# A change to a kernel

A Trainium2 kernel in Tile for eight cores. Each change is traced through the code before it is run; then its result is given, and at the end why.

## The inputs

From the reference program:

~~~python
kernel_name = 'mk_conv_seq_d2_conv_nchw96_r2_13c71b'
~~~

The reference program's inputs, by name, type and shape, before any split over the cores:

~~~text
x: bfloat16 [16, 48, 32, 32]
L0_conv_fc1_w: bfloat16 [48, 48]
L0_conv_fc1_b: bfloat16 [48]
L0_conv_fc1_s: bfloat16 [48]
L0_conv_fc1_t: bfloat16 [48]
L0_conv_ew: bfloat16 [96, 96]
L0_conv_eb: bfloat16 [96]
L0_conv_es: bfloat16 [96]
L0_conv_et: bfloat16 [96]
L0_conv_fc2_w: bfloat16 [48, 96]
L0_conv_fc2_b: bfloat16 [48]
L0_conv_fc2_s: bfloat16 [48]
L0_conv_fc2_t: bfloat16 [48]
L1_conv_w_f: bfloat16 [192, 96, 3, 3]
L1_conv_b_f: bfloat16 [192]
L1_conv_w_b: bfloat16 [192, 96, 3, 3]
L1_conv_b_b: bfloat16 [192]
L1_conv_w_proj: bfloat16 [48, 96]
L1_conv_gamma: bfloat16 [48]
L1_conv_beta: bfloat16 [48]
~~~

## The kernel

This version passes the check below.

~~~python
from contextlib import ExitStack
import numpy as np
from concourse import mybir
import concourse.bass as bass
F32 = mybir.dt.float32
BF = mybir.dt.bfloat16
U32 = mybir.dt.uint32
U16 = mybir.dt.uint16
AF = mybir.ActivationFunctionType
OP = mybir.AluOpType
AX = mybir.AxisListType
def input_shard_spec():
    return {"x": (("core_a", "core_b", "hbm"), None, None, None)}
def _consts():
    p = np.arange(128)
    eye = np.eye(128, dtype=np.float32)
    off = {}
    cols = []
    n = 0
    def put(name, a):
        nonlocal n
        off[name] = (n, n + a.shape[1])
        cols.append(a.astype(np.float32))
        n += a.shape[1]
    put("I", eye)
    put("IH", 0.5 * eye)
    put("IQ", 0.25 * eye)
    i2 = (p[:, None] % 64 == np.arange(64)[None]).astype(np.float32)
    put("NEG", -64.0 * i2)
    put("I2", i2)
    put("BO", -0.5 * (p[:, None] // 64 == p[None] // 64))
    put("MK", np.repeat((p[:, None] % 8 == np.arange(8)[None]).astype(np.float32), 64, axis=1))
    sel = np.zeros((128, 8, 128), np.float32)
    for q in range(128):
        sel[q, (q % 64) // 8, (q // 64) * 64:(q // 64) * 64 + 64] = 1
    nA = n
    put("SEL", sel.reshape(128, 1024))
    r = np.zeros((128, 2, 128), np.float32)
    r[np.arange(48), 0, np.arange(48)] = 1
    r[np.arange(48), 1, 64 + np.arange(48)] = 1
    put("R", r.reshape(128, 256))
    cb = np.concatenate(cols, 1)
    import ml_dtypes
    cb = cb.astype(ml_dtypes.bfloat16)
    cmb = ((p[:, None] % 64 == p[None] % 64) & (p[:, None] % 64 < 48)) / 16.0
    cf = np.concatenate([eye, (p % 64)[:, None], cmb], 1).astype(np.float32)
    return cb, off, cf, nA
def kernel(tc, ins, outs):
    nc = tc.nc
    out = outs[0][:, :, :, :]
    pe, act, dve, pool, sp = nc.tensor, nc.scalar, nc.vector, nc.gpsimd, nc.sync
    ET = mybir.EngineType
    cbn, off, cfn, nA = _consts()
    cbd = nc.inline_tensor(cbn, "kcb")
    cfd = nc.inline_tensor(cfn, "kcf")
    idd = [nc.dram_tensor("idx_scratch%d" % i, (2, 4096), BF) for i in range(2)]
    ins = {k: v[tuple(slice(None) for _ in v.shape)] for k, v in ins.items()}
    x = ins["x"]
    with tc.tile_pool(name="c", bufs=1) as cp, tc.tile_pool(name="w", bufs=2) as wp, \
            tc.tile_pool(name="za", bufs=2, space=bass.MemoryType.PSUM) as zap, \
            tc.tile_pool(name="zb", bufs=2, space=bass.MemoryType.PSUM) as zbp, \
            tc.tile_pool(name="pw", bufs=1, space=bass.MemoryType.PSUM) as pw_pool, \
            tc.tile_pool(name="ps", bufs=3, space=bass.MemoryType.PSUM) as pp, \
            tc.manual_schedule(engines={ET.PE, ET.Activation, ET.DVE, ET.Pool, ET.SP}):
        def ps(name):
            return pp.tile([128, 512], F32, name=name, tag="w")
        def psa(name):
            return zap.tile([128, 512], F32, name=name, tag="za")
        def psb(name):
            return zbp.tile([128, 512], F32, name=name, tag="zb")
        act.preload_act_table_set("sqrt_and_others")
        dm = cp.tile([128, 512], BF, name="dm")
        dve.memset(dm[:], 0.0)
        x2 = cp.tile([96, 2, 32, 32], BF, name="x2")
        xs = x.rearrange("b c h w -> c b (h w)")
        act.dma_start(out=x2[0:48].rearrange("c b h w -> c b (h w)"), in_=xs)
        act.dma_start(out=x2[48:96].rearrange("c b h w -> c b (h w)"), in_=xs)
        cb = cp.tile([128, cbn.shape[1]], BF, name="cb")
        fw = cp.tile([48, 48], BF, name="fw")
        cf = cp.tile([128, cfn.shape[1]], F32, name="cf")
        prm = {}
        def pcol(name, key, rows, n):
            t_ = cp.tile([128, 1], BF, name="prm_" + name)
            prm[name] = t_
            if len(rows) == 2:
                dve.memset(t_[:], 0.0)
            for r0 in rows:
                sp.dma_start(out=t_[r0:r0 + n], in_=ins[key].unsqueeze(1))
        x1 = cp.tile([128, 32, 2, 34], BF, name="x1")
        hs = cp.tile([128, 32, 2, 34], BF, name="hs")
        WX = cp.tile([128, 3, 4, 128], BF, name="WX")
        WH = cp.tile([128, 3, 4, 128], BF, name="WH")
        BT = cp.tile([128, 2, 8, 96], BF, name="BT")
        WcT = cp.tile([98, 2, 96], BF, name="WcT")
        xw = cp.tile([98, 2, 8, 2, 64], BF, name="xw")
        F = cp.tile([96, 2, 128], BF, name="F")
        PJ = cp.tile([128, 2, 128], BF, name="PJ")
        xn = cp.tile([128, 2, 8, 48], F32, name="xn")
        ysb = cp.tile([128, 4, 2, 4, 32], BF, name="ysb")
        xg = cp.tile([128, 4, 2, 4, 32], BF, name="xg")
        ally = cp.tile([128, 8, 4, 256], BF, name="ally")
        allx = cp.tile([128, 8, 1024], BF, name="allx")
        alls = cp.tile([128, 8, 2], F32, name="alls")
        wpj = cp.tile([48, 128], BF, name="wpj")
        snd = cp.tile([128, 2], F32, name="snd")
        mh = cp.tile([128, 1], F32, name="mh")
        sp.dma_start(out=fw[:], in_=ins["L0_conv_fc1_w"])
        pcol("fs", "L0_conv_fc1_s", (0,), 48)
        pcol("fb", "L0_conv_fc1_b", (0,), 48)
        pcol("ft", "L0_conv_fc1_t", (0,), 48)
        sp.dma_start(out=cb[:, 0:384], in_=cbd[:, 0:384])
        sp.dma_start(out=cf[:], in_=cfd[:])
        sp.dma_start(out=cb[:, 384:nA], in_=cbd[:, 384:nA])
        ewt = cp.tile([96, 96], BF, name="ewt")
        sp.dma_start(out=ewt[:], in_=ins["L0_conv_ew"])
        pcol("es", "L0_conv_es", (0,), 96)
        pcol("eb", "L0_conv_eb", (0,), 96)
        pcol("et", "L0_conv_et", (0,), 96)
        sp.dma_start(out=cb[:, nA:], in_=cbd[:, nA:])
        f2w = cp.tile([48, 96], BF, name="f2w")
        sp.dma_start(out=f2w[:], in_=ins["L0_conv_fc2_w"])
        pcol("s2", "L0_conv_fc2_s", (0, 64), 48)
        pcol("b2", "L0_conv_fc2_b", (0, 64), 48)
        pcol("t2", "L0_conv_fc2_t", (0, 64), 48)
        dve.memset(wpj[:], 0.0)
        sp.dma_start(out=wpj[:].rearrange("o (d c) -> o d c", d=2)[:, :, 0:48],
                     in_=ins["L1_conv_w_proj"].rearrange("o (d c) -> o d c", d=2))
        pcol("ga", "L1_conv_gamma", (0, 64), 48)
        pcol("be", "L1_conv_beta", (0, 64), 48)
        def C(name, rows=slice(None)):
            a, b = off[name]
            return cb[rows, a:b]
        def P(name, n=128):
            return prm[name][0:n]
        I = C("I")
        IF = cf[:, 0:128]
        jcol = cf[:, 128:129]
        CMB = cf[:, 129:257]
        warm = pw_pool.tile([128, 512], F32, name="warm")
        def dummy(k=1, n=208):
            for _ in range(k):
                pe.matmul(warm[:, 0:n], lhsT=dm[:, 0:128], rhs=dm[:, 0:n], start=True, stop=True)
        whl = cp.tile([96, 3, 98], BF, name="whl")
        Ts = [None] * 33
        Ts[0] = wp.tile([112, 4, 64], F32, name="T", bufs=3)
        dve.memset(whl[:, 1, 96:98], 0.0)
        dve.memset(Ts[0][:, 3], 0.0)
        dve.memset(snd[:], 0.0)
        dve.memset(mh[:], 1e-5)
        pool.memset(xw[96:98].rearrange("p a b c d -> p (a b c d)").bitcast(U32), 0x3F803F80)
        pool.memset(F[:].rearrange("p a b -> p (a b)").bitcast(U32), 0)
        pool.memset(PJ[:].rearrange("p a b -> p (a b)").bitcast(U32), 0)
        wraw = cp.tile([128, 4 * 864], BF, name="wraw")
        for d, k in enumerate(("L1_conv_w_f", "L1_conv_w_b")):
            src = ins[k].rearrange("(g o) i a b -> o g (i a b)", g=4)
            dst = wraw[:].rearrange("p (g f) -> p g f", g=4)
            pool.dma_start(out=dst[64 * d:64 * d + 48], in_=src)
        def pads(t_):
            v_ = t_[:].rearrange("p s b w -> p (s b) w")
            pool.memset(v_[0:128, :, 0:34:33], 0.0)
        dummy(k=22)
        x2v = x2[:].rearrange("c b (wr r) (wc k) -> c b wr r wc k", wr=4, wc=4)
        WR = [(0, 3), (1, 2)]
        def xwcopy(hf, w, fn):
            for b in range(2):
                o_ = xw[0:96, hf, 4 * b:4 * b + 4, w, :].rearrange("p q (r k) -> p r q k", r=8)
                fn(o_, x2v[:, b, WR[hf][w]])
        xwcopy(0, 0, dve.tensor_copy)
        xwcopy(0, 1, act.copy)
        xwcopy(1, 0, pool.tensor_copy)
        xwcopy(1, 1, pool.tensor_copy)
        pls = {}
        def lstm_mm(i):
            xh, kw = divmod(i, 3)
            pl = psa("pl")
            for g in range(4):
                o0 = g * 864 + xh * 432
                sc = ("IH" if g != 2 else "I") if xh == 0 else ("IQ" if g != 2 else "IH")
                for d in range(2):
                    r = slice(64 * d, 64 * d + 48)
                    src = wraw[r, o0:o0 + 432].rearrange("p (i k) -> p i k", k=9)[:, :, 3 + kw]
                    pe.matmul(pl[r, g * 48:g * 48 + 48], lhsT=src, rhs=C(sc)[r, 64 * d:64 * d + 48], start=True, stop=True)
            pls[i] = pl
        def lstm_ev(i):
            xh, kw = divmod(i, 3)
            Wd = (WX, WH)[xh]
            plv = pls[i][:, 0:192].rearrange("p (g o) -> p g o", g=4)
            act.copy(Wd[0:48, kw, :, 0:48], plv[0:48])
            act.copy(Wd[64:112, kw, :, 64:112], plv[64:112])
        weffb = cp.tile([48, 49], F32, name="weffb")
        dve.tensor_scalar(weffb[:, 0:48], fw[:], P("fs", 48), None, OP.mult)
        dve.tensor_scalar(weffb[:, 48:49], P("fb", 48), P("fs", 48), P("ft", 48), OP.mult, OP.add)
        whm = cp.tile([48, 98], BF, name="whm")
        dve.tensor_copy(whm[:, 0:48], weffb[:, 0:48])
        dve.tensor_copy(whm[:, 96:97], weffb[:, 48:49])
        dve.tensor_tensor(whm[:, 48:96], weffb[:, 0:48], whm[:, 0:48], OP.subtract)
        dve.tensor_tensor(whm[:, 97:98], weffb[:, 48:49], whm[:, 96:97], OP.subtract)
        pw = ps("pw")
        pe.matmul(pw[0:98, 0:48], lhsT=whm[:], rhs=I[0:48, 0:48], start=True, stop=True)
        W1T = cp.tile([98, 48], BF, name="W1T")
        act.copy(W1T[:], pw[0:98, 0:48])
        dve.memset(WX[:], 0.0)
        for d, k in enumerate(("L1_conv_b_f", "L1_conv_b_b")):
            bsrc = ins[k].rearrange("(u g o) -> u g o", u=1, g=4)
            sp.dma_start(out=WX[48:49, 1, :, 64 * d:64 * d + 48], in_=bsrc)
            sp.dma_start(out=WX[49:50, 1, 2, 64 * d:64 * d + 48], in_=bsrc[:, 2])
        def pair_ap(hf, p, k=98):
            return xw[0:k, hf, p].rearrange("p w n -> p (w n)")
        ss = cp.tile([128, 2, 8], F32, name="ss")
        mx = cp.tile([128, 2, 8], F32, name="mx")
        rn = cp.tile([128, 2, 8], F32, name="rn")
        sqv = cp.tile([128, 2, 8], F32, name="sqv")
        nods, sqs, Dqs, xnTs, Gs = [], [], [], [], [[], []]
        for hf in range(2):
            nd = ps("nd")
            ndv = nd[:, 0:384].rearrange("p (q c) -> p q c", q=8)
            for p in range(8):
                pe.matmul(ndv[:, p], lhsT=pair_ap(hf, p), rhs=W1T[:], start=(p == 0), stop=True, skip_group_check=True)
            nods.append(ndv)
        for hf in range(2):
            sq = wp.tile([128, 384], F32, name="sq")
            act.activation(sq[:], nods[hf], AF.Square)
            sqs.append(sq)
        def norms(hf):
            dve.tensor_reduce(ss[:, hf], sqs[hf][:].rearrange("p (q c) -> p q c", q=8), AX.X, OP.add)
            dve.tensor_scalar(mx[:, hf], ss[:, hf], 1e-24, None, OP.max)
            dve.tensor_scalar(sqv[:, hf], ss[:, hf], 1e24, 1.0, OP.mult, OP.min)
            act.activation(mx[:, hf], mx[:, hf], AF.Sqrt)
            Dq = wp.tile([128, 8, 64], BF, name="Dq")
            pool.tensor_tensor(Dq[:], C("I2").unsqueeze(1).to_broadcast([128, 8, 64]),
                               sqv[:, hf].unsqueeze(2).to_broadcast([128, 8, 64]), OP.mult)
            Dqs.append(Dq)
        def normalize(hf):
            dve.reciprocal(rn[:, hf], mx[:, hf])
            for j in range(2):
                q = slice(4 * j, 4 * j + 4)
                dve.tensor_tensor(xn[:, hf, q], nods[hf][:, q], rn[:, hf, q].unsqueeze(2).to_broadcast([128, 4, 48]), OP.mult)
        def transp(hf, js=(0, 1)):
            if len(xnTs) <= hf:
                xnTs.append([[wp.tile([128, 4, 64], F32, name="xnT%d%d" % (j, w)) for w in range(2)] for j in range(2)])
            xnT = xnTs[hf]
            for j in js:
                pts = [(psa, psb)[j]("pt") for w in range(2)]
                for p in range(4):
                    for w in range(2):
                        r = slice(64 * w, 64 * w + 64)
                        ptv = pts[w][:, 0:256].rearrange("p (q n) -> p q n", q=4)
                        pe.matmul(ptv[64 * w:64 * w + 48, p], lhsT=xn[r, hf, 4 * j + p, :], rhs=IF[r, r], start=True, stop=True)
                for w in range(2):
                    r = slice(64 * w, 64 * w + 48)
                    (act.copy if w == 0 or hf == 1 else dve.tensor_copy)(
                        xnT[j][w][r], pts[w][r, 0:256].rearrange("p (q n) -> p q n", q=4))
        def gram_pre(hf, j):
            G = (psb if (hf, j) == (1, 1) else ps)("G")
            Gv = G[:, 0:256].rearrange("p (q m) -> p q m", q=4)
            pe.matmul(Gv, lhsT=I, rhs=C("NEG").unsqueeze(1).to_broadcast([128, 4, 64]), start=True, stop=False, skip_group_check=True)
            Gs[hf].append(Gv)
        def gram_dq(hf, j):
            pe.matmul(Gs[hf][j], lhsT=C("BO"), rhs=Dqs[hf][:, 4 * j:4 * j + 4], start=False, stop=False, skip_group_check=True)
        def gram(hf, j):
            for p in range(4):
                for w in range(2):
                    a = xnTs[hf][j][w][64 * w:64 * w + 48, p]
                    pe.matmul(Gs[hf][j][64 * w:64 * w + 64, p], lhsT=a, rhs=a, start=False, stop=True, skip_group_check=True)
        esb = cp.tile([96, 1], F32, name="esb")
        pe1 = psa("pe1")
        eT = cp.tile([48, 3, 96], F32, name="eT")
        wc = cp.tile([96, 3, 49], F32, name="wc")
        bA = cp.tile([96, 1], F32, name="bA")
        for j in range(2):
            pe.matmul(pe1[0:48, j * 96:j * 96 + 96], lhsT=ewt[:, 48 * j:48 * j + 48], rhs=I[0:96, 0:96], start=True, stop=True)
        norms(0)
        act.copy(eT[:, 2], pe1[0:48, 0:96])
        act.copy(eT[:, 1], pe1[0:48, 96:192])
        gram_pre(0, 0)
        dummy(k=8)
        esf = cp.tile([96, 1], F32, name="esf")
        normalize(0)
        dve.tensor_tensor(eT[:, 0], eT[:, 2], eT[:, 1], OP.subtract)
        norms(1)
        pool.tensor_copy(esf[:], P("es", 96))
        pool.tensor_scalar(esb[:], P("eb", 96), P("es", 96), P("et", 96), OP.mult, OP.add)
        dummy(k=4)
        transp(0, (0,))
        transp(0, (1,))
        normalize(1)
        pe2 = psa("pe2")
        for j in range(3):
            pe.matmul(pe2[0:96, 49 * j:49 * j + 49], lhsT=eT[:, j], rhs=weffb[:], start=True, stop=True)
        gram_dq(0, 0)
        dummy(k=2)
        gram(0, 0)
        gram_pre(0, 1)
        gram_dq(0, 1)
        gram(0, 1)
        act.activation(wc[:].rearrange("p a b -> p (a b)"), pe2[0:96, 0:147], AF.Identity, scale=esf[:])
        act.preload_act_table_set("gelu_and_others")
        pool.tensor_copy(whl[:, :, 0:48], wc[:, :, 0:48])
        pool.tensor_tensor(whl[:, :, 48:96], wc[:, :, 0:48], whl[:, :, 0:48], OP.subtract)
        pool.tensor_tensor(bA[:], wc[:, 2, 48:49], esb[:], OP.add)
        for j in (0,):
            pool.tensor_copy(whl[:, j, 96:97], bA[:])
            pool.tensor_tensor(whl[:, j, 97:98], bA[:], whl[:, j, 96:97], OP.subtract)
        pool.memset(x1[32:64].rearrange("p a b c -> p (a b c)").bitcast(U32), 0x3F003F00)
        pads(x1)
        ibs, v8s, i8s = [], [], []
        OH1 = cp.tile([128, 8, 512], BF, name="OH1")
        idxB = cp.tile([128, 2, 8, 512], BF, name="idxB")
        Ds = [None, None]
        idxTs = [None, None]
        for hf in range(2):
            v8s.append(cp.tile([128, 8, 8], F32, name="v8_%d" % hf))
            i8s.append(cp.tile([128, 8, 8], U32, name="i8_%d" % hf))
        def topk(hf, p, lag=1):
            if p < 8:
                dve.max(v8s[hf][:, p], Gs[hf][p // 4][:, p % 4])
            if p >= lag:
                dve.max_index(i8s[hf][:, p - lag], v8s[hf][:, p - lag], Gs[hf][(p - lag) // 4][:, (p - lag) % 4])
        def indices(hf):
            ib = wp.tile([128, 64], BF, name="ib")
            dve.tensor_copy(ib[:], i8s[hf][:].rearrange("p a b -> p (a b)"))
            pi = (psa, ps)[hf]("pi")
            for w in range(2):
                r = slice(64 * w, 64 * w + 64)
                pe.matmul(pi[r, 0:64], lhsT=ib[r, :], rhs=I[r, r], start=True, stop=True)
            idxT = wp.tile([128, 64], BF, name="idxT")
            (dve.tensor_copy if hf == 0 else act.copy)(idxT[:], pi[:, 0:64])
            sp.dma_start(out=idd[hf][:, :].rearrange("w (q n) -> (w q) n", n=64), in_=idxT[:])
            idxTs[hf] = idxT
        def idx_bcast(hf, p0, p1):
            for w in range(2):
                srcd = idd[hf][w:w + 1, 512 * p0:512 * p1].to_broadcast([64, 512 * (p1 - p0)])
                sp.dma_start(out=idxB[64 * w:64 * w + 64, hf, p0:p1].rearrange("p a b -> p (a b)"), in_=srcd)
        def make_D(hf):
            D = wp.tile([128, 8, 64], BF, name="D")
            dve.tensor_tensor(D[:], idxTs[hf][:].unsqueeze(1).to_broadcast([128, 8, 64]),
                              C("MK").rearrange("p (a b) -> p a b", a=8), OP.mult)
            Ds[hf] = D
        pf = [None]
        def fc2_weights():
            f2s = cp.tile([48, 96], BF, name="f2s")
            pool.tensor_scalar(f2s[:], f2w[:], P("s2", 48), None, OP.mult)
            pf = psa("pf")
            pe.matmul(pf[0:96, 0:48], lhsT=f2s[:], rhs=I[0:48, 0:48], start=True, stop=True)
            act.copy(F[:, 0, 0:48], pf[0:96, 0:48])
            act.copy(F[:, 1, 64:112], pf[0:96, 0:48])
        be2 = cp.tile([112, 1], F32, name="be2")
        def proj_weights():
            pj = ps("pj")
            pe.matmul(pj[:, 0:48], lhsT=wpj[:], rhs=C("IH")[0:48, 0:48], start=True, stop=True)
            act.copy(PJ[0:48, 0, 0:48], pj[0:48, 0:48])
            act.copy(PJ[64:112, 0, 64:112], pj[64:112, 0:48])
            act.copy(PJ[0:48, 1, 64:112], pj[0:48, 0:48])
            act.copy(PJ[64:112, 1, 0:48], pj[64:112, 0:48])
        for p in range(10):
            topk(0, p, 2)
        pool.memset(WH[:].rearrange("p a b c -> p (a b c)").bitcast(U32), 0)
        pads(hs)
        pool.memset(ysb[96:128].rearrange("p a b c d -> p (a b c d)").bitcast(U32), 0)
        dummy(k=2)
        transp(1)
        pe3 = psa("pe3")
        for j in range(2):
            pe.matmul(pe3[0:98, 96 * j:96 * j + 96], lhsT=whl[:, j], rhs=I[0:96, 0:96], start=True, stop=True)
        act.copy(WcT[:], pe3[0:98, 0:192].rearrange("p (a b) -> p a b", a=2))
        for j in range(2):
            gram_pre(1, j)
            gram_dq(1, j)
            gram(1, j)
        def half_ops(hf, modes):
            ops = []
            st = {}
            def add(eng, cost, fn, *a):
                ops.append((eng, cost, fn, a))
            hm = wp.tile([96, 8, 2, 64], BF, name="hm")
            hmT = wp.tile([128, 8, 96], BF, name="hmT")
            bts = {}
            def bt_mm(q):
                pb = (psa, ps)[hf]("pbt")
                for p in range(4):
                    pe.matmul(pb[:, p * 96:p * 96 + 96], lhsT=pair_ap(hf, 4 * q + p, 96), rhs=WcT[0:96, 1], start=True, stop=True)
                bts[q] = pb
            def bt_ev(q):
                act.copy(BT[:, hf, 4 * q:4 * q + 4], bts[q][:, 0:384].rearrange("p (a b) -> p a b", a=4))
            def oh_mm(p):
                pb = (psa, ps)[hf]("pbc")
                pe.matmul(pb[:], lhsT=C("SEL")[:, 128 * p:128 * p + 128], rhs=Ds[hf][:].rearrange("p a b -> p (a b)"), start=True, stop=True)
                st["pbc", p] = pb
            def oh_ev(p):
                if modes[p] == "P":
                    OH = wp.tile([128, 512], BF, name="OH", bufs=4)
                    dve.tensor_scalar(OH[:], st["pbc", p][:], jcol, None, OP.is_equal)
                elif modes[p] == "S":
                    OH = wp.tile([128, 512], BF, name="OH", bufs=4)
                    dve.tensor_scalar(OH[:], idxB[:, hf, p], jcol, None, OP.is_equal)
                else:
                    OH = OH1[:, p]
                    pool.tensor_scalar(OH, idxB[:, hf, p], jcol, None, OP.is_equal)
                st["OH", p] = OH
            def pgv(p, h):
                if ("pg", p, h) not in st:
                    ns = 5 - h
                    st["pg", p, h] = ps("pg")[:, 0:96 * ns].rearrange("p (s o) -> p s o", s=ns)
                return st["pg", p, h]
            def a_mm(p, h):
                pe.matmul(pgv(p, h), lhsT=pair_ap(hf, p), rhs=WcT[:, 0].unsqueeze(1).to_broadcast([98, 5 - h, 96]),
                          start=(h == 0), stop=True, skip_group_check=True)
            def g_mm(p, h):
                o_ = pgv(p, h)
                for k in range(5 - h):
                    for w in range(2):
                        r = slice(64 * w, 64 * w + 64)
                        kk = 4 * h + k
                        lhs = C("I2")[r] if k == 4 else st["OH", p][r, 64 * kk:64 * kk + 64]
                        pe.matmul(o_[r, k], lhsT=lhs, rhs=BT[r, hf, p], start=(h == 1 and k == 0), stop=True, skip_group_check=True)
            def pair_mm(p):
                a_mm(p, 0)
                g_mm(p, 0)
                g_mm(p, 1)
                a_mm(p, 1)
            def gelu(p, h):
                if p % 2 == 0 and h == 0:
                    st["gl", p // 2] = wp.tile([128, 2, 9, 96], BF, name="gl")
                act.activation(st["gl", p // 2][:, p % 2, (0, 5)[h]:(5, 9)[h]], st["pg", p, h], AF.Gelu)
            def tree(p0, n, lvl):
                gl = st["gl", p0 // 2][:, p0 % 2:p0 % 2 + n]
                o_ = hmT[:, p0:p0 + n]
                if lvl == 0:
                    t1 = st["t1"] = wp.tile([128, n, 4, 96], BF, name="t1_%d" % n)
                    dve.tensor_tensor(t1[:], gl[:, :, 0:4], gl[:, :, 5:9], OP.max)
                elif lvl == 1:
                    t1 = st["t1"]
                    t2 = st["t2"] = wp.tile([128, n, 2, 96], BF, name="t2_%d" % n)
                    dve.tensor_tensor(t2[:], t1[:, :, 0:2], t1[:, :, 2:4], OP.max)
                elif lvl == 2:
                    t2 = st["t2"]
                    dve.tensor_tensor(o_, t2[:, :, 0], t2[:, :, 1], OP.max)
                else:
                    dve.tensor_tensor(o_, o_, gl[:, :, 4], OP.max)
            def hm_mm(b, p0=0, p1=4):
                st["hp", b, p0] = hp = (psb if hf == 0 else ps)("hp")
                for p in range(p0, p1):
                    pe.matmul(hp[0:96, 128 * p:128 * p + 128], lhsT=hmT[:, 4 * b + p], rhs=I, start=(p == p0), stop=True, skip_group_check=True)
            def hm_ev(b, p0=0, p1=4):
                act.copy(hm[:, 4 * b + p0:4 * b + p1], st["hp", b, p0][0:96, 128 * p0:128 * p1].rearrange("p (a w n) -> p a w n", a=p1 - p0, w=2))
            def fc2(sw, b, kk=None):
                qs = slice(4 * b, 4 * b + 4)
                for k in (range(2) if kk is None else (kk,)):
                    w = k ^ sw
                    if b == 0:
                        st["po", sw, k] = (psa if hf == 0 and sw == 0 else ps)("po")
                    o_ = st["po", sw, k][:, 256 * b:256 * b + 256].rearrange("p (q n) -> p q n", q=4)
                    pe.matmul(o_, lhsT=C("R")[0:48, 128 * k:128 * k + 128],
                              rhs=xw[0:48, hf, qs, w], start=(b == 0), stop=False, skip_group_check=True)
                    pe.matmul(o_, lhsT=F[:, k], rhs=hm[:, qs, w], start=False, stop=True, skip_group_check=True)
            def fc2_ev(sw, k, b, h=None):
                wr = WR[hf][k ^ sw]
                rows = slice(64 * k, 64 * k + 48)
                src = st["po", sw, k][rows, 256 * b:256 * b + 256].rearrange("p (q r k) -> p r q k", q=4, r=8)
                if k == 0:
                    dst = x1[rows, 8 * wr:8 * wr + 8, b, 1:33]
                else:
                    s0 = 31 - 8 * wr
                    dst = x1[rows, s0 - 7:s0 + 1, b, 1:33]
                    src = src[:, ::-1]
                dst = dst.rearrange("p r (q k) -> p r q k", q=4)
                if h is not None:
                    dst, src = dst[:, 4 * h:4 * h + 4], src[:, 4 * h:4 * h + 4]
                if k == 0:
                    act.activation(dst, src, AF.Identity, bias=be2[rows])
                else:
                    dve.tensor_scalar(dst, src, be2[rows], None, OP.add)
            return locals()
        def run(ops):
            for eng, cost, fn, a in ops:
                fn(*a)
        H0 = half_ops(0, "PPPPSSSS")
        H1 = half_ops(1, "SSSSSSSS")
        H = H0
        indices(0)
        idx_bcast(0, 4, 8)
        make_D(0)
        for q in range(2):
            H["bt_mm"](q)
            H["bt_ev"](q)
        for i in range(3):
            lstm_mm(i)
            lstm_ev(i)
        for p in (0, 1):
            H["oh_mm"](p)
        H["oh_ev"](0)
        H["oh_ev"](1)
        for p in range(10):
            topk(1, p, 2)
        indices(1)
        idx_bcast(1, 0, 8)
        H["a_mm"](0, 0)
        for p in range(8):
            H["g_mm"](p, 0)
            H["gelu"](p, 0)
            H["g_mm"](p, 1)
            H["a_mm"](p, 1)
            H["gelu"](p, 1)
            if p + 2 < 4:
                H["oh_mm"](p + 2)
            if p + 1 < 8:
                H["a_mm"](p + 1, 0)
            if p + 2 < 8:
                H["oh_ev"](p + 2)
            if p in (1, 3, 5):
                for l in range(4):
                    H["tree"](p - 1, 2, l)
            if p in (2, 3, 4):
                lstm_mm(p + 1)
                lstm_ev(p + 1)
            if p == 4:
                fc2_weights()
                dve.tensor_scalar(be2[:], P("b2", 112), P("s2", 112), P("t2", 112), OP.mult, OP.add)
            if p in (5, 6):
                H1["bt_mm"](p - 5)
                H1["bt_ev"](p - 5)
            if p == 6:
                for l in range(4):
                    H["tree"](p, 1, l)
                H["hm_mm"](0)
                H["hm_ev"](0)
            if p == 7:
                H["fc2"](0, 0)
                for k in range(2):
                    H["fc2_ev"](0, k, 0)
                for l in range(4):
                    H["tree"](p, 1, l)
                H1["oh_ev"](0)
                H1["oh_ev"](1)
                H["hm_mm"](1, 0, 3)
                H["hm_ev"](1, 0, 3)
        dummy(k=8)
        H["hm_mm"](1, 3, 4)
        H["hm_ev"](1, 3, 4)
        H["fc2"](0, 1)
        for h in range(2):
            for k in range(2):
                H["fc2_ev"](0, k, 1, h)
        peq = [[] for _ in range(40)]
        slB = [[] for _ in range(40)]
        slA = [[] for _ in range(40)]
        late = [[] for _ in range(40)]
        def H1f(name, *a):
            return lambda: H1[name](*a)
        for p in range(8):
            t = p
            peq[t] += [H1f("pair_mm", p)]
            slB[t] += [H1f("gelu", p, 0)]
            slA[t] += [H1f("gelu", p, 1)]
            if p + 2 < 8:
                slB[t] += [H1f("oh_ev", p + 2)]
            if p in (2, 4, 6):
                slA[t] += [H1f("tree", p - 2, 2, 0), H1f("tree", p - 2, 2, 1)]
                slA[t + 1] += [H1f("tree", p - 2, 2, 2), H1f("tree", p - 2, 2, 3)]
        peq[7] += [H1f("hm_mm", 0)]
        slA[7] += [H1f("hm_ev", 0)]
        for i, (Hh, k) in enumerate(((H1, 0), (H1, 1), (H0, 0), (H0, 1))):
            tt = 9 + i
            for b in range(2):
                late[tt] += [lambda Hh=Hh, k=k, b=b: Hh["fc2"](1, b, k)]
            for b in range(2):
                late[tt] += [lambda Hh=Hh, k=k, b=b: Hh["fc2_ev"](1, k, b)]
        endq = [H1f("tree", 6, 2, l) for l in range(4)]
        endq += [lambda: dummy(k=6)]
        endq += [H1f("fc2", 0, 0), H1f("fc2_ev", 0, 0, 0), H1f("fc2_ev", 0, 1, 0), H1f("hm_mm", 1), H1f("hm_ev", 1),
                 H1f("fc2", 0, 1), H1f("fc2_ev", 0, 0, 1), H1f("fc2_ev", 0, 1, 1)]
        st6 = cp.tile([112, 4, 6], F32, name="st6")
        yp = None
        yq = warm[:, 256:512]
        BW = "p (b w) -> p b w"
        GORD = "figo"
        GW = {"i": 0, "f": 1, "g": 2, "o": 3}
        za = {}
        zb = {}
        def xpart(u, part):
            if part == 0:
                za[u] = zap.tile([128, 2, 3, 64], F32, name="za", tag="za")
            elif u % 4 == 0:
                zb[u // 4] = zbp.tile([128, 8, 64], F32, name="zb", tag="zb")
            for gi in ((0, 1), (2, 3))[part]:
                if gi < 3:
                    o_ = za[u][:, :, gi]
                    st_ = gi == 0
                else:
                    o_ = zb[u // 4][:, 2 * (u % 4):2 * (u % 4) + 2]
                    st_ = u % 4 == 0
                for kw in (1, 0, 2):
                    pe.matmul(o_.rearrange("p s (b w) -> p s b w", b=2), lhsT=WX[0:112, kw, GW[GORD[gi]]],
                              rhs=x1[0:112, 2 * u:2 * u + 2, :, kw:kw + 32], start=(kw == 1 and st_), stop=False, skip_group_check=True)
        def proj(t):
            nonlocal yp
            s = t - 16
            if s % 4 == 0:
                yp = ps("yp")
            ymm(yp[:, 64 * (s % 4):64 * (s % 4) + 64], t)
        def ymm(dst, t):
            yv = dst.rearrange("p (b w) -> p b w", b=2)
            pe.matmul(yv, lhsT=PJ[0:112, 0], rhs=hs[0:112, t, :, 1:33], start=True, stop=False, skip_group_check=True)
            pe.matmul(yv, lhsT=PJ[0:112, 1], rhs=hs[0:112, 31 - t, :, 1:33], start=False, stop=True, skip_group_check=True)
        def yevac(c, d):
            src = yp[:, 0:256].rearrange("p (s b w) -> p b s w", s=4, b=2)
            if d == 0:
                act.copy(ysb[0:64, c], src[0:64])
            else:
                act.copy(ysb[64:112, c], src[64:112, :, ::-1])
        def ybn(c, bn):
            dve.bn_stats(st6[:, c], bn[0:112, 0:256])
        ccx = ExitStack()
        cc = None
        def ysend(c):
            cc.remote_dma_broadcast_einops(ally[0:64, :, c], ysb[0:64, c].rearrange("p b s w -> p (b s w)"), remote_sem=cc.sems[c], repeat="R p f -> S p R f")
            cc.remote_dma_broadcast_einops(ally[64:128, :, 3 - c], ysb[64:128, c].rearrange("p b s w -> p (b s w)"), remote_sem=cc.sems[c], repeat="R p f -> S p R f")
        TS = 8
        zf = {}
        zo2 = {}
        def xpart2(c, u, part):
            bs = slice(c, c + 1)
            if part == 0:
                zf[c, u] = (zap.tile([128, 2, 3, 32], F32, name="za", tag="za") if c == 0
                            else pp.tile([128, 2, 3, 32], F32, name="za", tag="w"))
                for kw in (1, 0, 2):
                    for gi in range(3):
                        pe.matmul(zf[c, u][:, :, gi], lhsT=WX[0:112, kw, GW[GORD[gi]]], rhs=x1[0:112, 2 * u:2 * u + 2, c, kw:kw + 32],
                                  start=(kw == 1 and gi == 0), stop=False, skip_group_check=True)
            else:
                new = u in (4, 12)
                if new:
                    zo2[c, (u - 4) // 8] = zbp.tile([128, 16, 32], F32, name="zb", tag="zb")
                o_ = zo2[c, (u - 4) // 8][:, 2 * ((u - 4) % 8):2 * ((u - 4) % 8) + 2]
                for kw in (1, 0, 2):
                    pe.matmul(o_, lhsT=WX[0:112, kw, GW["o"]], rhs=x1[0:112, 2 * u:2 * u + 2, c, kw:kw + 32],
                              start=(kw == 1 and new), stop=False, skip_group_check=True)
        def hpart(c, t):
            u = t // 2
            z = zf[c, u][:, t % 2]
            zo = zo2[c, (u - 4) // 8][:, t - 8 - 16 * ((u - 4) // 8)]
            for gi in range(4):
                for kw in range(3):
                    pe.matmul(z[:, gi] if gi < 3 else zo, lhsT=WH[0:112, kw, GW[GORD[gi]]], rhs=hs[0:112, t - 1, c, kw:kw + 32],
                              start=False, stop=(kw == 2), skip_group_check=True)
        ogs, ths = {}, {}
        uvs = {}
        def csl(c):
            return slice(32 * c, 32 * c + 32)
        def c_fig(c, t):
            act.activation(Ts[t][:, 0:3, csl(c)], zf[c, t // 2][0:112, t % 2], AF.Tanh)
        def c_og(c, t):
            u = t // 2
            ogs[c] = wp.tile([112, 32], F32, name="og%d" % c)
            act.activation(ogs[c][:], zo2[c, (u - 4) // 8][0:112, t - 8 - 16 * ((u - 4) // 8)], AF.Tanh)
        def c_uv(c, t):
            T = Ts[t]
            uvs[c] = wp.tile([112, 2, 32], F32, name="uv%d" % c)
            dve.scalar_tensor_tensor(uvs[c][:], T[:, 0:2, csl(c)], 1.0, T[:, 3:1:-1, csl(c)], OP.add, OP.mult)
        def c_c(c, t):
            if Ts[t + 1] is None:
                Ts[t + 1] = wp.tile([112, 4, 64], F32, name="T", bufs=3)
            dve.scalar_tensor_tensor(Ts[t + 1][:, 3, csl(c)], uvs[c][:, 0], 0.5, uvs[c][:, 1], OP.mult, OP.add)
        def c_th(c, t):
            ths[c] = wp.tile([112, 32], F32, name="th%d" % c)
            act.activation(ths[c][:], Ts[t + 1][:, 3, csl(c)], AF.Tanh, scale=0.5)
        def c_hs(c, t):
            dve.scalar_tensor_tensor(hs[0:112, t, c, 1:33], ogs[c][:], 1.0, ths[c][:], OP.add, OP.mult)
        def send_x():
            nonlocal cc
            pool.memset(xg[32:64].rearrange("p c b s w -> p (c b s w)").bitcast(U32), 0)
            pool.memset(xg[96:128].rearrange("p c b s w -> p (c b s w)").bitcast(U32), 0)
            for b in range(2):
                pool.tensor_copy(xg[0:48, :, b], x1[0:48, 16:32, b, 1:33].rearrange("p (c s) w -> p c s w", c=4))
                pool.tensor_copy(xg[64:112, :, b], x1[64:112, 31:15:-1, b, 1:33].rearrange("p (c s) w -> p c s w", c=4))
            cc = ccx.enter_context(tc.collective(replica_groups=[list(range(8))], shared_outs=[ally[:], allx[:], alls[:]], sems=6))
            cc.remote_dma_broadcast_einops(allx[:], xg[:].rearrange("p c b s w -> p (c b s w)"), remote_sem=cc.sems[5], repeat="R p f -> S p R f")
        xpart(0, 0)
        xpart(0, 1)
        for t in range(TS):
            z = za[t // 2][:, t % 2]
            zo = zb[t // 8][:, t % 8]
            if t > 0:
                for gi in range(4):
                    for kw in range(3):
                        pe.matmul((z[:, gi] if gi < 3 else zo).rearrange(BW, b=2), lhsT=WH[0:112, kw, GW[GORD[gi]]], rhs=hs[0:112, t - 1, :, kw:kw + 32],
                                  start=False, stop=(kw == 2), skip_group_check=True)
            u = t // 2 + 1
            if u < 4:
                xpart(u, t % 2)
            for f in peq[t]:
                f()
            T = Ts[t]
            og = wp.tile([112, 64], F32, name="og")
            act.activation(T[:, 0:3], z[0:112], AF.Tanh)
            act.activation(og[:], zo[0:112], AF.Tanh)
            uv = wp.tile([112, 2, 64], F32, name="uv")
            dve.scalar_tensor_tensor(uv[:], T[:, 0:2], 1.0, T[:, 3:1:-1], OP.add, OP.mult)
            Ts[t + 1] = wp.tile([112, 4, 64], F32, name="T", bufs=3)
            dve.scalar_tensor_tensor(Ts[t + 1][:, 3], uv[:, 0], 0.5, uv[:, 1], OP.mult, OP.add)
            for f in slB[t]:
                f()
            th = wp.tile([112, 64], F32, name="th")
            act.activation(th[:], Ts[t + 1][:, 3], AF.Tanh, scale=0.5)
            dve.scalar_tensor_tensor(hs[0:112, t, :, 1:33], og[:].rearrange(BW, b=2), 1.0, th[:].rearrange(BW, b=2), OP.add, OP.mult)
            for f in slA[t]:
                f()
            if t == 2:
                proj_weights()
        for tt in range(8, 10):
            for f in peq[tt] + slB[tt] + slA[tt]:
                f()
            peq[tt], slB[tt], slA[tt] = [], [], []
        for f in endq:
            f()
        for c in range(2):
            xpart2(c, 4, 0)
            xpart2(c, 4, 1)
        fa = [[] for _ in range(40)]
        fb = [[] for _ in range(40)]
        for t in range(20, 32, 4):
            c = (t - 20) // 4
            fb[t] += [lambda c=c: yevac(c, 0)]
            fa[t + 1] += [lambda c=c: ybn(c, yp)]
            fb[t + 1] += [lambda c=c: yevac(c, 1), lambda c=c: ysend(c)]
        for t in range(9, 13):
            fa[t] += late[t][2:3]
            fb[t] += late[t][3:]
        fb[16] += [send_x]
        for t in range(TS, 32):
            u = t // 2 + 1
            swap = u == 12 and t % 2 == 1
            hpart(0, t)
            for f in late[t][:2]:
                f()
            if u < 16 and not swap:
                xpart2(0, u, t % 2)
            dummy(k=1)
            c_fig(0, t)
            c_uv(0, t)
            if t > TS:
                c_th(1, t - 1)
                c_hs(1, t - 1)
            c_og(0, t)
            c_c(0, t)
            if swap:
                xpart2(0, u, 1)
            for f in fa[t]:
                f()
            hpart(1, t)
            if u < 16 and not swap:
                xpart2(1, u, t % 2)
            if t > 16 and not (t % 4 == 1 and t > 17):
                if t % 4 == 2 and t > 18:
                    proj(t - 2)
                proj(t - 1)
            if t > 28:
                ymm(yq[:, 64 * (t - 29):64 * (t - 29) + 64], t - 1)
            dummy(k=1)
            c_th(0, t)
            c_hs(0, t)
            c_fig(1, t)
            c_og(1, t)
            c_uv(1, t)
            c_c(1, t)
            if swap:
                xpart2(1, u, 1)
            for f in fb[t]:
                f()
        c_th(1, 31)
        c_hs(1, 31)
        proj(31)
        ymm(yq[:, 192:256], 31)
        ybn(3, yq)
        yevac(3, 0)
        yevac(3, 1)
        act.preload_act_table_set("sqrt_and_others")
        mv = cp.tile([112, 2], F32, name="mv")
        dve.bn_aggr(mv[:], st6[:])
        dve.tensor_copy(snd[0:112, 0:1], mv[:, 0:1])
        dve.scalar_tensor_tensor(snd[0:112, 1:2], mv[:, 0:1], mv[:, 0:1], mv[:, 1:2], OP.mult, OP.add)
        cc.remote_dma_broadcast_einops(alls[:], snd[:], remote_sem=cc.sems[4], repeat="R p f -> S p R f")
        ysend(3)
        cc.wait_inc(cc.sems[5], 16, acquire=[allx[:]])
        cc.wait_inc(cc.sems[4], 16, acquire=[alls[:]])
        for c in range(4):
            cc.wait_inc(cc.sems[c], 32, acquire=[ally[0:64, :, c], ally[64:128, :, 3 - c]])
        ccx.close()
        ssum = cp.tile([128, 2], F32, name="ssum")
        dve.tensor_reduce(ssum[:], alls[:].rearrange("p r f -> p f r"), AX.X, OP.add)
        pst = ps("pst")
        pe.matmul(pst[:, 0:2], lhsT=CMB, rhs=ssum[:], start=True, stop=True)
        va = cp.tile([128, 4], F32, name="va")
        sb = cp.tile([128, 2], F32, name="sb")
        dve.tensor_scalar(va[:, 1:2], pst[:, 0:1], pst[:, 0:1], pst[:, 1:2], OP.mult, OP.subtract)
        dve.tensor_scalar(va[:, 3:4], pst[:, 0:1], -1.0, P("ga"), OP.mult, OP.mult)
        act.activation(va[:, 2:3], va[:, 1:2], AF.Sqrt, scale=-1.0, bias=mh[:])
        dve.reciprocal(va[:, 2:3], va[:, 2:3])
        dve.scalar_tensor_tensor(sb[:, 1:2], va[:, 3:4], va[:, 2:3], P("be"), OP.mult, OP.add)
        dve.tensor_tensor(sb[:, 0:1], va[:, 2:3], P("ga"), OP.mult)
        ov = out.rearrange("(r b) c h w -> c r b (h w)", r=8)
        yrs, frs, yts = {}, {}, {}
        def fin_act(r):
            yrs[r] = wp.tile([112, 1024], BF, name="yr", bufs=5)
            act.activation(yrs[r][:], ally[0:112, r].rearrange("p c f -> p (c f)"), AF.Relu, scale=sb[0:112, 0:1], bias=sb[0:112, 1:2])
        def fin_dve(r):
            yt = wp.tile([112, 1024], BF, name="yt", bufs=2)
            yrs[r] = wp.tile([112, 1024], BF, name="yrd", bufs=2)
            dve.tensor_scalar(yt[:], ally[0:112, r].rearrange("p c f -> p (c f)"), sb[0:112, 0:1], sb[0:112, 1:2], OP.mult, OP.add)
            yts[r] = yt
        def fin_relu(r):
            dve.tensor_scalar(yrs[r][:], yts[r][:], 0.0, None, OP.max)
        def fin_add(r, eng):
            fr = frs.get(r // 2)
            if fr is None:
                fr = frs[r // 2] = cp.tile([112, 2, 2, 16, 32], BF, name="fr%d" % (r // 2))
            eng.tensor_tensor(fr[:, r % 2].rearrange("p b (c s) w -> p c b (s w)", c=4), yrs[r][:].rearrange("p (c b f) -> p c b f", c=4, b=2),
                              allx[0:112, r].rearrange("p (c b f) -> p c b f", c=4, b=2), OP.add)
        def fin_out(r0, n, q=sp):
            src = frs[r0 // 2][:, r0 % 2:r0 % 2 + n]
            for d in range(2):
                dst = out[2 * r0:2 * r0 + 2 * n, :, 16 - 16 * d:32 - 16 * d, :].rearrange("b c h w -> c b (h w)")
                (sp, q)[d].dma_start(out=dst, in_=src[64 * d:64 * d + 48].rearrange("p r b s w -> p (r b) (s w)"))
        fin_act(1)
        fin_act(4)
        fin_dve(0)
        fin_relu(0)
        fin_add(0, dve)
        fin_out(0, 1, act)
        fin_act(3)
        fin_dve(2)
        fin_add(1, dve)
        fin_out(1, 1, act)
        fin_act(5)
        fin_add(4, pool)
        fin_relu(2)
        fin_dve(6)
        fin_add(2, dve)
        fin_out(2, 1, act)
        fin_act(7)
        fin_add(3, dve)
        fin_out(3, 1, act)
        fin_relu(6)
        fin_add(5, dve)
        fin_out(4, 2, act)
        fin_add(6, dve)
        fin_out(6, 1, act)
        fin_add(7, dve)
        fin_out(7, 1, act)
~~~

## The check

Each version is built for the chip and then run in the instruction-level simulator with its race detector on. The run must end, and the outputs must be finite and agree with the reference within bounds. A version can fail by a data race, a semaphore race, a deadlock, NaN or inf, wrong values, a read of memory that it has not written, or a refusal by the build. The simulator fills memory that was never written with NaN and refuses most reads of bytes that still belong to an earlier tile. Tile gives a tile its slot at its first write; tiles of one tag take their slots in the order in which the code first writes them, while other ready work may be reordered; a deadlock over slots is found when the kernel is built. The race detector takes semaphore waits and drains, with what follows from them, as order. Queue order serves between TensorE's matmuls and transposes, except in the row-tile case below; on another engine it does not order a compute instruction's write after an earlier compute instruction's read, whatever the distance. It also counts as data races, when nothing orders them, two engines on one PSUM bank and 32-partition quadrant, reads included; two matmuls from different row tiles of one tiling mode into one bank and quadrant; and two Pool instructions in which different Q7 cores both read or both write the same 16 partitions, the cores being counted from each operand's start partition. A wait on an engine's compute instruction covers its earlier compute instructions. Most reads of SBUF or PSUM bytes last written under another tensor's name are refused, padding included.

## Change 1, to the kernel above

~~~diff
--- before.py
+++ after.py
@@ -79,13 +79,13 @@
         fw = cp.tile([48, 48], BF, name="fw")
         cf = cp.tile([128, cfn.shape[1]], F32, name="cf")
         prm = {}
-        def pcol(name, key, rows, n):
+        def pcol(name, key, rows, n, q=sp):
             t_ = cp.tile([128, 1], BF, name="prm_" + name)
             prm[name] = t_
             if len(rows) == 2:
                 dve.memset(t_[:], 0.0)
             for r0 in rows:
-                sp.dma_start(out=t_[r0:r0 + n], in_=ins[key].unsqueeze(1))
+                q.dma_start(out=t_[r0:r0 + n], in_=ins[key].unsqueeze(1))
         x1 = cp.tile([128, 32, 2, 34], BF, name="x1")
         hs = cp.tile([128, 32, 2, 34], BF, name="hs")
         WX = cp.tile([128, 3, 4, 128], BF, name="WX")
@@ -106,8 +106,8 @@
         mh = cp.tile([128, 1], F32, name="mh")
         sp.dma_start(out=fw[:], in_=ins["L0_conv_fc1_w"])
         pcol("fs", "L0_conv_fc1_s", (0,), 48)
-        pcol("fb", "L0_conv_fc1_b", (0,), 48)
-        pcol("ft", "L0_conv_fc1_t", (0,), 48)
+        pcol("fb", "L0_conv_fc1_b", (0,), 48, pool)
+        pcol("ft", "L0_conv_fc1_t", (0,), 48, pool)
         sp.dma_start(out=cb[:, 0:384], in_=cbd[:, 0:384])
         sp.dma_start(out=cf[:], in_=cfd[:])
         sp.dma_start(out=cb[:, 384:nA], in_=cbd[:, 384:nA])
@@ -150,11 +150,8 @@
         pool.memset(xw[96:98].rearrange("p a b c d -> p (a b c d)").bitcast(U32), 0x3F803F80)
         pool.memset(F[:].rearrange("p a b -> p (a b)").bitcast(U32), 0)
         pool.memset(PJ[:].rearrange("p a b -> p (a b)").bitcast(U32), 0)
-        wraw = cp.tile([128, 4 * 864], BF, name="wraw")
-        for d, k in enumerate(("L1_conv_w_f", "L1_conv_w_b")):
-            src = ins[k].rearrange("(g o) i a b -> o g (i a b)", g=4)
-            dst = wraw[:].rearrange("p (g f) -> p g f", g=4)
-            pool.dma_start(out=dst[64 * d:64 * d + 48], in_=src)
+        pool.memset(WX[:].rearrange("p a b c -> p (a b c)").bitcast(U32), 0)
+        pool.memset(WH[:].rearrange("p a b c -> p (a b c)").bitcast(U32), 0)
         def pads(t_):
             v_ = t_[:].rearrange("p s b w -> p (s b) w")
             pool.memset(v_[0:128, :, 0:34:33], 0.0)
@@ -169,6 +166,11 @@
         xwcopy(0, 1, act.copy)
         xwcopy(1, 0, pool.tensor_copy)
         xwcopy(1, 1, pool.tensor_copy)
+        wraw = cp.tile([128, 4 * 864], BF, name="wraw")
+        for d, k in enumerate(("L1_conv_w_f", "L1_conv_w_b")):
+            src = ins[k].rearrange("(g o) i a b -> o g (i a b)", g=4)
+            dst = wraw[:].rearrange("p (g f) -> p g f", g=4)
+            pool.dma_start(out=dst[64 * d:64 * d + 48], in_=src)
         pls = {}
         def lstm_mm(i):
             xh, kw = divmod(i, 3)
@@ -199,7 +201,6 @@
         pe.matmul(pw[0:98, 0:48], lhsT=whm[:], rhs=I[0:48, 0:48], start=True, stop=True)
         W1T = cp.tile([98, 48], BF, name="W1T")
         act.copy(W1T[:], pw[0:98, 0:48])
-        dve.memset(WX[:], 0.0)
         for d, k in enumerate(("L1_conv_b_f", "L1_conv_b_b")):
             bsrc = ins[k].rearrange("(u g o) -> u g o", u=1, g=4)
             sp.dma_start(out=WX[48:49, 1, :, 64 * d:64 * d + 48], in_=bsrc)
@@ -269,29 +270,29 @@
         bA = cp.tile([96, 1], F32, name="bA")
         for j in range(2):
             pe.matmul(pe1[0:48, j * 96:j * 96 + 96], lhsT=ewt[:, 48 * j:48 * j + 48], rhs=I[0:96, 0:96], start=True, stop=True)
-        norms(0)
+        gram_pre(0, 0)
         act.copy(eT[:, 2], pe1[0:48, 0:96])
         act.copy(eT[:, 1], pe1[0:48, 96:192])
-        gram_pre(0, 0)
-        dummy(k=8)
+        norms(0)
+        dve.tensor_tensor(eT[:, 0], eT[:, 2], eT[:, 1], OP.subtract)
+        dummy(k=10)
         esf = cp.tile([96, 1], F32, name="esf")
         normalize(0)
-        dve.tensor_tensor(eT[:, 0], eT[:, 2], eT[:, 1], OP.subtract)
         norms(1)
         pool.tensor_copy(esf[:], P("es", 96))
         pool.tensor_scalar(esb[:], P("eb", 96), P("es", 96), P("et", 96), OP.mult, OP.add)
-        dummy(k=4)
+        pe2 = psa("pe2")
+        for j in range(3):
+            pe.matmul(pe2[0:96, 49 * j:49 * j + 49], lhsT=eT[:, j], rhs=weffb[:], start=True, stop=True)
+        dummy(k=5)
         transp(0, (0,))
         transp(0, (1,))
         normalize(1)
-        pe2 = psa("pe2")
-        for j in range(3):
-            pe.matmul(pe2[0:96, 49 * j:49 * j + 49], lhsT=eT[:, j], rhs=weffb[:], start=True, stop=True)
+        gram_pre(0, 1)
         gram_dq(0, 0)
-        dummy(k=2)
+        gram_dq(0, 1)
+        dummy(k=3)
         gram(0, 0)
-        gram_pre(0, 1)
-        gram_dq(0, 1)
         gram(0, 1)
         act.activation(wc[:].rearrange("p a b -> p (a b)"), pe2[0:96, 0:147], AF.Identity, scale=esf[:])
         act.preload_act_table_set("gelu_and_others")
@@ -316,13 +317,14 @@
                 dve.max(v8s[hf][:, p], Gs[hf][p // 4][:, p % 4])
             if p >= lag:
                 dve.max_index(i8s[hf][:, p - lag], v8s[hf][:, p - lag], Gs[hf][(p - lag) // 4][:, (p - lag) % 4])
-        def indices(hf):
+        def indices(hf, fill=lambda: None):
             ib = wp.tile([128, 64], BF, name="ib")
             dve.tensor_copy(ib[:], i8s[hf][:].rearrange("p a b -> p (a b)"))
             pi = (psa, ps)[hf]("pi")
             for w in range(2):
                 r = slice(64 * w, 64 * w + 64)
                 pe.matmul(pi[r, 0:64], lhsT=ib[r, :], rhs=I[r, r], start=True, stop=True)
+            fill()
             idxT = wp.tile([128, 64], BF, name="idxT")
             (dve.tensor_copy if hf == 0 else act.copy)(idxT[:], pi[:, 0:64])
             sp.dma_start(out=idd[hf][:, :].rearrange("w (q n) -> (w q) n", n=64), in_=idxT[:])
@@ -354,18 +356,19 @@
             act.copy(PJ[64:112, 1, 0:48], pj[64:112, 0:48])
         for p in range(10):
             topk(0, p, 2)
-        pool.memset(WH[:].rearrange("p a b c -> p (a b c)").bitcast(U32), 0)
         pads(hs)
         pool.memset(ysb[96:128].rearrange("p a b c d -> p (a b c d)").bitcast(U32), 0)
-        dummy(k=2)
-        transp(1)
         pe3 = psa("pe3")
         for j in range(2):
             pe.matmul(pe3[0:98, 96 * j:96 * j + 96], lhsT=whl[:, j], rhs=I[0:96, 0:96], start=True, stop=True)
         act.copy(WcT[:], pe3[0:98, 0:192].rearrange("p (a b) -> p a b", a=2))
+        dummy(k=2)
+        transp(1)
         for j in range(2):
             gram_pre(1, j)
             gram_dq(1, j)
+        dummy(k=3)
+        for j in range(2):
             gram(1, j)
         def half_ops(hf, modes):
             ops = []
@@ -477,23 +480,23 @@
         H0 = half_ops(0, "PPPPSSSS")
         H1 = half_ops(1, "SSSSSSSS")
         H = H0
-        indices(0)
-        idx_bcast(0, 4, 8)
-        make_D(0)
         for q in range(2):
             H["bt_mm"](q)
             H["bt_ev"](q)
-        for i in range(3):
+        indices(0, lambda: topk(1, 0, 2))
+        idx_bcast(0, 4, 8)
+        make_D(0)
+        topk(1, 1, 2)
+        topk(1, 2, 2)
+        for p in (0, 1):
+            H["oh_mm"](p)
+        for i in range(2):
             lstm_mm(i)
             lstm_ev(i)
-        for p in (0, 1):
-            H["oh_mm"](p)
         H["oh_ev"](0)
         H["oh_ev"](1)
-        for p in range(10):
+        for p in range(3, 10):
             topk(1, p, 2)
-        indices(1)
-        idx_bcast(1, 0, 8)
         H["a_mm"](0, 0)
         for p in range(8):
             H["g_mm"](p, 0)
@@ -510,9 +513,12 @@
             if p in (1, 3, 5):
                 for l in range(4):
                     H["tree"](p - 1, 2, l)
-            if p in (2, 3, 4):
-                lstm_mm(p + 1)
-                lstm_ev(p + 1)
+            if p == 1:
+                indices(1)
+                idx_bcast(1, 0, 8)
+            if p in (2, 3, 4, 5):
+                lstm_mm(p)
+                lstm_ev(p)
             if p == 4:
                 fc2_weights()
                 dve.tensor_scalar(be2[:], P("b2", 112), P("s2", 112), P("t2", 112), OP.mult, OP.add)
~~~

### Trace

1. The diff, hunk by hunk.
   - `pcol` gains a queue argument, and "fb" and "ft" load from the Pool queue.
   - Pool memsets of `WX` and `WH` are added early. The `wraw` DMAs move after the `xwcopy` calls. `dve.memset(WX[:], 0.0)` and the later `WH` memset go.
   - In the gram section, `gram_pre(0, 0)` moves before the `eT` copies. `norms(0)` and the `eT[:, 0]` subtract are reordered.
   - `pe2` (tag "za", bufs=2) and its three matmuls move ahead of `transp(0, ...)`. `gram_pre(0, 1)` (tag "w", bufs=3) and `gram_dq(0, 1)` move ahead of `gram(0, 0)`.
   - `indices` gains `fill`.
   - `pe3` and `WcT` move ahead of `transp(1)`. The grams of half 1 are split into two loops.
   - `bt_mm`/`bt_ev` go before `indices(0)`. Three `topk(1, p, 2)` calls move up, `oh_mm` goes before `lstm_mm`, and `indices(1)` moves into the loop at p == 1. `lstm_mm` now runs at 0, 1, then 2 to 5.

2. Parameter queue. Does a Pool DMA into `prm_fb` and `prm_ft` need something it lacks? Source and destination are both parameter data into a BF tile exactly as the SP queue did, on rows 0:48, and `dve.tensor_scalar(weffb[:, 48:49], ...)` reads those rows under the same tile names. The semaphores come from the tile accesses, so the read waits for the landing. Closed.

3. `WX` and `WH` zeroing. Who writes before the first read? `pool.memset(WX...)` covers 128 x 3*4*128 bf16 = 3072 bytes per partition, 768 words. The bias DMAs into rows 48 and 49 and the `lstm_ev` copies come later in the code and overlap those bytes, so they are ordered after the memset. `WH` is zeroed before `lstm_ev(3)`. On Pool the neighbours `F`, `PJ`, `WX`, `WH` are different tiles, each written from partition 0 with the same core split. The `wraw` DMAs, now after the two Pool `xwcopy` calls, still precede `lstm_mm(0)` in the code. Closed.

4. Tag "w" around the gram section. First writes in order: `pw`, `nd` 0, `nd` 1, then G(0,0), which takes `pw`'s slot. `pw`'s reader `act.copy(W1T...)` was issued earlier. G(0,1) takes `nd` 0's slot, whose last reader is `normalize(0)` on DVE, ahead in the code and dependent only on `norms(0)`. G(1,0) takes `nd` 1's slot, released by `normalize(1)`. These releases need nothing that PE issues later. Closed.

5. Tag "za" around the moved `pe2`. Two slots exist. First writes in code order:
   - `pe1`: slot 0. Readers: the two `act.copy(eT...)` calls, issued before anything below.
   - `pe2`: slot 1. Its one reader is `act.activation(wc..., pe2[0:96, 0:147], ..., scale=esf[:])`.
   - `transp(0, (0,))`: `pts = [(psa, psb)[j]("pt") for w in range(2)]` with j = 0 gives two "za" tiles, pt0 and pt1.
   
   Before the change the order was `pe1`, pt0, pt1, `pe2`: pt1 needed `pe1`'s release and `pe2` needed pt0's or pt1's, all from earlier copies. Now pt0 takes slot 0 once `pe1` is read, and pt1 must take slot 1, which `pe2` holds. Question: can `pe2` be released before pt1's first write?

6. Engine orders, by hand. The kernel runs under `tc.manual_schedule(engines={ET.PE, ET.Activation, ET.DVE, ET.Pool, ET.SP})`, which reads as keeping each listed engine in the written order.
   - PE: the `pe2` matmuls j = 0, 1, 2; `dummy(k=5)`; then `for p in range(4): for w in range(2)`: p=0,w=0 into pt0; p=0,w=1 into pt1; p=1,w=0 into pt0; ... p=3,w=0; p=3,w=1.
   - ACT after the square root of `norms(1)`: `act.copy` of xnT[0][0] from pt0 (w == 0); next `act.copy` of xnT[1][0] from the j = 1 tile in "zb"; then, after both grams, the `wc` activation that reads `pe2`.
   
   PE's second transposing matmul (p=0,w=1) is the first write of pt1 and waits for the `wc` activation. That activation stands behind the xnT[0][0] copy on ACT. The copy reads all four q blocks of pt0, `pts[w][r, 0:256]`, so it needs p=3,w=0, which stands behind p=0,w=1 on PE. The cycle is pt1's first write, `wc` activation, xnT[0][0] copy, p=3,w=0 matmul, pt1's first write. No other slot exists: "za" has bufs=2, pt0 is in use and `pe2` is unread.

7. Could the `wc` activation move ahead? Its operands are ready early: `pe2` is written, and `esf` comes from `pool.tensor_copy(esf[:], P("es", 96))`. A schedule that pulls it before the two xnT copies would break the cycle. The manual schedule naming ET.Activation speaks against that; the lines defining it are not printed, so this is the remaining doubt. The DVE copies for w == 1 do not help, since they only read pt1.

8. The other moved tiles, briefly.
   - `pe3` before `transp(1)` has the same shape, but its reader `act.copy(WcT...)` is issued before the transposes, so its slot returns in time.
   - pbt 0 and 1, then `pi`: each `bt_ev` precedes. Closed.
   - `oh_mm(0)` and `oh_mm(1)` fill both "za" slots, and `lstm_mm(0)` then waits for `oh_ev(0)` on DVE. Ahead of it there stand `topk(1, 0..2)` and `make_D(0)`, all fed by earlier PE work. It ends.
   - `indices(1)` at p == 1: "w" order is pg(1,0), pg(1,1), pg(2,0), `pi`. `pi` takes pg(1,0)'s slot, freed by `gelu(1, 0)` ahead. pg(2,1) takes pg(1,1)'s slot. Closed.
   - `topk(1, 0, 2)` inside `fill` reads Gs[1][0], complete since `gram(1, 0)`. Closed.

9. Weighing. The memsets, queues, "w" tiles and later "za" tiles close. The one fault is the "za" cycle of steps 5 and 6, which holds on every schedule that keeps ACT and PE in written order, and which a build-time slot search should report before any value is computed. The forecast is a deadlock over the slots of tag "za", with `pe2` unread while pt1 needs its slot.

Verdict before the run: it deadlocks (chance of passing: 6 in 100).

### Result

The version deadlocked.

~~~text
concourse.bass_interp.DeadlockException: Deadlock detected!
Tile pt_325 (needed by I-327, InstMatmult from kernel.py::249) is waiting for a slot of tag 'za' of pool 'za' (bufs=2); all of that tag's slots are held by pe2_311, pt_324.
If the tiles on a line above must be live at the same time, raise bufs= for their tag or give some of them another tag.
Core 0, ins I-328, InstMatmult from kernel.py::249 deadlocked waiting for instruction I-327, InstMatmult from kernel.py::249 to start in instruction I-328
Core 0, ins I-329, InstMatmult from kernel.py::249 deadlocked waiting for instruction I-327, InstMatmult from kernel.py::249 to start in instruction I-329
Core 0, ins I-332, InstMatmult from kernel.py::249 deadlocked waiting for instruction I-328, InstMatmult from kernels/tile_own_8
~~~

## Trying a fix

Steps 5 and 6 found this: pt_325, wanted by I-327, waits while pe2_311 and pt_324 hold both "za" slots. One repair is to give pe2 a slot that the transposes do not need; "zb" would repeat the cycle in transp(0, (1,)), so "w" serves.

~~~diff
--- before.py
+++ after.py
@@ -282,5 +282,5 @@
         pool.tensor_copy(esf[:], P("es", 96))
         pool.tensor_scalar(esb[:], P("eb", 96), P("es", 96), P("et", 96), OP.mult, OP.add)
-        pe2 = psa("pe2")
+        pe2 = ps("pe2")
         for j in range(3):
             pe.matmul(pe2[0:96, 49 * j:49 * j + 49], lhsT=eT[:, j], rhs=weffb[:], start=True, stop=True)
~~~

Both "za" slots are now free for pt once pe1 is read. The risk moves to "w", three slots: pe2 follows normalize(0), G(0,1) follows normalize(1), and G(1,0) follows the wc activation, none of which waits for later PE work. The three live Gram-side tiles fit exactly. The reordered indices(1) and oh_mm part also closes by hand, but the deadlock has hidden it from the run. Chance of passing: 85 in 100.

The patched version passed the check.

The run confirms that giving `pe2` a "w" slot ends the deadlock and that no second fault was hidden; the patched version was not run on a chip. It is a cure that keeps every moved line. By slot order `pe2` now waits for `normalize(0)`, and `gram_pre(0, 1)` for `normalize(1)` instead. By the code, writing the `wc` activation before `transp(0, (0,))` would also break the cycle.

## Why change 1 failed

The deciding rule is that tiles of one tag are first written in code order into its `bufs` slots, and a slot comes back only after its tile's last use, here the last read. The order of the first writes comes from the check's description; the message shows the second half, with both slots held by `pe2` and the first transpose tile.

In the original kernel `pe2` came after the transposes of half 0. Their first "za" tile took the slot not yet used, and the second needed only the slot of `pe1`, whose readers, the two `eT` copies, were already issued.

On a chip. The build stops while the instructions are being ordered, so no program exists and nothing reaches a chip.

The trace in hindsight. The forecast was right, by the right cause, which steps 5 and 6 decided. Step 7 left open whether the `wc` activation could be pulled ahead, a doubt about `tc.manual_schedule`, whose definition is not printed; the deadlock shows that the build did not do so. Step 8 named no second fault, and the patched version keeps those moves and passes.

To carry over. When the first write of a tile is moved ahead of others of its tag, count the tag's slots. Where a later tile can only get the moved tile's slot, check that no use of the moved tile waits for the later tile's first write, whether directly, through data, or through the order that any engine keeps.
